# A change to a kernel

A Trainium2 kernel in Tile for eight cores. Each change is traced through the code before it is run; then its result is given, and at the end why.

## The inputs

From the reference program:

~~~python
kernel_name = 'mk_xattn_ffn_d1_seqx_r4_71cc5c'
~~~

The reference program's inputs, by name, type and shape, before any split over the cores:

~~~text
x: bfloat16 [4, 1024, 256]
ctx_768: bfloat16 [4, 64, 192]
L0_xattn_Wq: bfloat16 [256, 1024]
L0_xattn_Wk: bfloat16 [192, 1024]
L0_xattn_Wv: bfloat16 [192, 1024]
L0_xattn_Wo: bfloat16 [1024, 256]
L0_xattn_bo: bfloat16 [256]
L0_ffn_gate_w: bfloat16 [8, 256]
L0_ffn_gate_b: bfloat16 [8]
L0_ffn_w1: bfloat16 [8, 256, 352]
L0_ffn_b1: bfloat16 [8, 352]
L0_ffn_w3: bfloat16 [8, 256, 352]
L0_ffn_b3: bfloat16 [8, 352]
L0_ffn_w2: bfloat16 [8, 352, 256]
L0_ffn_b2: bfloat16 [8, 256]
L0_ffn_sw1: bfloat16 [256, 352]
L0_ffn_sb1: bfloat16 [352]
L0_ffn_sw3: bfloat16 [256, 352]
L0_ffn_sb3: bfloat16 [352]
L0_ffn_sw2: bfloat16 [352, 256]
L0_ffn_sb2: bfloat16 [256]
~~~

## The kernel

This version passes the check below.

~~~python
import numpy as np
import ml_dtypes
import concourse.bass as bass
import concourse.tile as tile
from concourse import mybir
from concourse.kernels.custom_comms.mesh import tile_mesh_allgather_device
BF = mybir.dt.bfloat16
F32 = mybir.dt.float32
AF = mybir.ActivationFunctionType
OP = mybir.AluOpType
AX = mybir.AxisListType
D = 256
C = 192
NH = 16
NP = 8
E = 8
HE = 352
NT = 4
TOK = 512
NHALF = 2
HT = NT // NHALF
HTOK = HT * 128
NJ = 25
EPS = 1e-5
def input_shard_spec():
    return {
        "x": (("core_a", "core_b"), "hbm", None),
        "ctx_768": (("core_a", "core_b"), None, None),
    }
def _consts():
    k = np.zeros((128, 176), np.float32)
    k[:, :128] = np.eye(128)
    sel_d = k[:, 128:160].reshape(128, 4, 8)
    sel_d = np.zeros((128, 2, 2, 8), np.float32)
    for g in range(2):
        for s in range(2):
            for c in range(2):
                sel_d[64 * c:64 * c + 64, g, s, 4 * g + 2 * s + c] = 1.0
    k[:, 128:160] = sel_d.reshape(128, 32)
    for i in range(2):
        for p in range(NP):
            k[64 * i + p, 160 + p] = 1.0
            k[64 * i + 8 + p, 160 + p] = 1.0
        for q in range(4):
            k[64 * i + q, 168 + q] = 1.0
        k[64 * i + 8:64 * i + 16, 172] = 1.0
    return k.astype(ml_dtypes.bfloat16)
def kernel(tc, ins, outs):
    nc = tc.nc
    cst_d = nc.inline_tensor(_consts(), name="const_k")
    x_d = ins["x"]
    ctx_d = ins["ctx_768"]
    out = outs[0]
    ENG = mybir.EngineType
    with tc.sbuf_pool(name="wts", bufs=1) as wp, \
            tc.sbuf_pool(name="work", bufs=2) as kp, \
            tc.psum_pool(name="psum", bufs=1) as pp:
        def mm_tile(shape, dtype=F32, name="mm"):
            return pp.tile(shape, dtype, name=name, tag="mm", bufs=7)
        def wt(shape, dtype, name):
            return wp.tile(shape, dtype, name=name)
        ldma = nc.sync.dma_start
        adma = nc.scalar.dma_start
        xs = wt([128, NT, D], BF, "xs")
        cst = wt([128, 176], BF, "cst")
        ident = cst[:, 0:128]
        ctxs = wt([64, C], BF, "ctxs")
        wk = wt([128, 2, 1024], BF, "wk")
        wv = wt([128, 2, 1024], BF, "wv")
        wq = wt([128, 2, 1024], BF, "wq")
        wo = wt([128, NP, D], BF, "wo")
        bob = wt([128, D], BF, "bob")
        gbb = wt([128, E], BF, "gbb")
        gw = wt([8, D], BF, "gw")
        br = wt([64, 128], BF, "br")
        b2x = wt([128, D], BF, "b2x")
        w1s = wt([128, 2, NJ * 128], BF, "w1s")
        w3s = wt([128, 2, NJ * 128], BF, "w3s")
        w2s = wt([128, NJ, D], BF, "w2s")
        ktbd = wt([128, NP, 128], BF, "ktbd")
        epst = wt([128, 1], F32, "epst")
        warm = wt([128, 512], BF, "warm")
        ctxT = wt([128, 2, 64], BF, "ctxT")
        nm = wt([128, NT, 2, 64], BF, "nm")
        rw = wt([128, NT, 2, 64], BF, "rw")
        sel_d = wt([128, 4, 8, 8], BF, "sel_d")
        sel_r = wt([128, NP, 64], BF, "sel_r")
        sel_w = wt([128, 4, 128], BF, "sel_w")
        lom = wt([128, 1], F32, "lom")
        ebase = wt([128, 16], F32, "ebase")
        nhalf = wt([128, 2], F32, "nhalf")
        gT = wt([128, 2, E], BF, "gT")
        bT = wt([128, 64], F32, "bT")
        vT = wt([128, NP, 64], BF, "vT")
        bmat = wt([128, 2, 2, 2, D], BF, "bmat")
        xf = wt([128, NT, D], F32, "x1")
        H2 = range(NHALF)
        xnT = [wt([128, 2, HTOK], BF, "xnT%d" % h) for h in H2]
        xn2T = [wt([128, 2, HTOK], BF, "xn2T%d" % h) for h in H2]
        xloT = [wt([128, 2, HTOK], BF, "xloT%d" % h) for h in H2]
        qT = [wt([128, NP, HTOK], BF, "qT%d" % h) for h in H2]
        mT = [wt([128, HTOK], BF, "mT%d" % h) for h in H2]
        PT = [wt([128, 2, 2, 2, HTOK], BF, "PT%d" % h) for h in H2]
        PN = [wt([128, 2, 2, 2, HTOK], BF, "PN%d" % h) for h in H2]
        rT = [wt([128, HTOK], BF, "rT%d" % h) for h in H2]
        rwT = [wt([128, HTOK], BF, "rwT%d" % h) for h in H2]
        rwB = [wt([128, E, HTOK], BF, "rwB%d" % h) for h in H2]
        every = wp.tile([128, 8, NT * D], BF, name="every")
        mine = wp.tile([128, NT * D], BF, name="mine")
        vcopy = nc.vector.tensor_copy
        acopy = nc.scalar.copy
        xv = x_d[0].rearrange("(p t) d -> p t d", t=NT)
        ldma(out=xs[:, 0:2, :], in_=xv[:, 0:2, :])
        def loads():
            ldma(out=wk[:, 0, :], in_=ins["L0_xattn_Wk"][0:128, :])
            ldma(out=wk[0:64, 1, :], in_=ins["L0_xattn_Wk"][128:192, :])
            ldma(out=xs[:, 2:4, :], in_=xv[:, 2:4, :])
            ldma(out=wq[:], in_=ins["L0_xattn_Wq"].rearrange("(k p) h -> p k h", p=128))
            ldma(out=wv[:, 0, :], in_=ins["L0_xattn_Wv"][0:128, :])
            ldma(out=wv[0:64, 1, :], in_=ins["L0_xattn_Wv"][128:192, :])
            ldma(out=bob[:], in_=ins["L0_xattn_bo"][None, :].to_broadcast([128, D]))
            ldma(out=wo[:], in_=ins["L0_xattn_Wo"].rearrange("(k p) h -> p k h", p=128))
            ldma(out=gbb[:], in_=ins["L0_ffn_gate_b"][None, :].to_broadcast([128, E]))
            ldma(out=gw[:], in_=ins["L0_ffn_gate_w"][:, :])
            ldma(out=w3s[:, :, 2816:3168], in_=ins["L0_ffn_sw3"].rearrange("(k p) h -> p k h", p=128))
            ldma(out=w1s[:, :, 2816:3168], in_=ins["L0_ffn_sw1"].rearrange("(k p) h -> p k h", p=128))
            ldma(out=w2s[:, 22:24, :], in_=ins["L0_ffn_sw2"][0:256, :].rearrange("(k p) h -> p k h", p=128))
            ldma(out=w2s[0:96, 24, :], in_=ins["L0_ffn_sw2"][256:352, :])
            ldma(out=br[0:22, :], in_=ins["L0_ffn_b1"][:, :].flatten().rearrange("(t p) -> t p", p=128))
            ldma(out=br[22:24, :], in_=ins["L0_ffn_sb1"][0:256].rearrange("(t p) -> t p", p=128))
            ldma(out=br[24:25, 0:96], in_=ins["L0_ffn_sb1"][256:352][None, :])
            ldma(out=br[25:47, :], in_=ins["L0_ffn_b3"][:, :].flatten().rearrange("(t p) -> t p", p=128))
            ldma(out=br[47:49, :], in_=ins["L0_ffn_sb3"][0:256].rearrange("(t p) -> t p", p=128))
            ldma(out=br[49:50, 0:96], in_=ins["L0_ffn_sb3"][256:352][None, :])
            w2f = ins["L0_ffn_w2"][:, :, :].rearrange("e h d -> (e h) d").rearrange("(t p) d -> p t d", p=128)
            for e in range(E):
                for (src, dst) in (("L0_ffn_w3", w3s), ("L0_ffn_w1", w1s)):
                    ldma(out=dst[:, :, e * HE:(e + 1) * HE],
                         in_=ins[src][e].rearrange("(k p) h -> p k h", p=128))
                if e % 2 == 1:
                    lo, hi = [(0, 6), (6, 11), (11, 17), (17, 22)][e // 2]
                    ldma(out=w2s[:, lo:hi, :], in_=w2f[:, lo:hi, :])
                if e == 1:
                    for i in range(2):
                        ldma(out=b2x[64 * i:64 * i + 4, :], in_=ins["L0_ffn_b2"][4 * i:4 * i + 4, :])
                    ldma(out=b2x[4:5, :], in_=ins["L0_ffn_sb2"][None, :])
        def transpose(out_ap, in_ap, n):
            nc.tensor.transpose(out_ap, in_ap, ident[0:n, 0:n])
        def warmup(n):
            for _ in range(n):
                pw = mm_tile([128, 512], F32, "pw")
                nc.tensor.matmul(pw[:], lhsT=warm[:, 0:128], rhs=warm[:], start=True, stop=True)
        def proj(w, name):
            ps = mm_tile([128, NP, 64], F32, name)
            for p in range(NP):
                for k in range(2):
                    nc.tensor.matmul(ps[:, p, :], lhsT=w[:, k, p * 128:(p + 1) * 128], rhs=ctxT[:, k, :], start=(k == 0), stop=(k == 1))
            return ps
        class LN:
            def __init__(self, src, name):
                self.src, self.name = src, name
                self.st = kp.tile([128, HT, 6], F32, name=name + "_st")
                self.mv = kp.tile([128, HT, 2], F32, name=name + "_mv")
                self.rs = kp.tile([128, HT], F32, name=name + "_rs")
            def stats(self, t):
                nc.vector.bn_stats(self.st[:, t, :], self.src(t))
            def aggr(self):
                for t in range(HT):
                    nc.vector.bn_aggr(self.mv[:, t, :], self.st[:, t, :])
            def rstd_act(self):
                lv = kp.tile([128, HT], F32, name=self.name + "_lv")
                nc.scalar.activation(lv[:], self.mv[:, :, 1], AF.Ln, bias=epst[:, 0:1])
                nc.scalar.activation(self.rs[:], lv[:], AF.Exp, scale=-0.5)
            def rstd_pool(self):
                ve = kp.tile([128, HT], F32, name=self.name + "_ve")
                nc.vector.tensor_scalar_add(ve[:], self.mv[:, :, 1], EPS)
                nc.gpsimd.tensor_tensor(self.rs[:], ve[:], nhalf[:], OP.pow)
            def norm(self, eng, dst, t):
                eng.tensor_scalar(dst, self.src(t), self.mv[:, t, 0:1], self.rs[:, t:t + 1], OP.subtract, OP.mult)
        def tr(ph, src, t):
            for k in range(2):
                transpose(ph[:, k, t * 128:(t + 1) * 128], src[:, t, k * 128:(k + 1) * 128], 128)
        def q_proj(hf, engs):
            for q in range(4):
                ps = mm_tile([128, 2, HTOK], F32, "psq")
                for i in range(2):
                    p = 2 * q + i
                    for k in range(2):
                        nc.tensor.matmul(ps[:, i, :], lhsT=wq[:, k, p * 128:(p + 1) * 128], rhs=xnT[hf][:, k, :], start=(k == 0), stop=(k == 1))
                engs[q](qT[hf][:, 2 * q:2 * q + 2, :], ps[:])
        def s_max(hf):
            for g in range(2):
                for t in range(HT):
                    ps = mm_tile([128, 4, 2, 64], F32, "pss")
                    for j in range(4):
                        p = 4 * g + j
                        nc.tensor.matmul(ps[:, j], lhsT=qT[hf][:, p, t * 128:(t + 1) * 128], rhs=ktbd[:, p, :], start=True, stop=True)
                    nc.vector.tensor_reduce(nm[:, hf * HT + t, :, 4 * g:4 * g + 4], ps[:].rearrange("p j i k -> p i j k"), AX.X, OP.max, negate=True)
        def m_t(hf):
            pm = mm_tile([128, HTOK], BF, "pm")
            for t in range(HT):
                transpose(pm[:, t * 128:(t + 1) * 128], nm[:, hf * HT + t].rearrange("p i j -> p (i j)"), 128)
            vcopy(mT[hf][:], pm[:])
        def s_t(hf, g):
            ps = [mm_tile([128, 2, HTOK], F32, "pst%d" % i) for i in range(2)]
            for s in range(2):
                for kind in range(2):
                    for c in range(2):
                        for i in range(2):
                            p = 4 * g + 2 * s + c
                            r = slice(64 * i, 64 * i + 64)
                            o = ps[i][64 * c:64 * c + 64, s, :]
                            if kind == 0:
                                nc.tensor.matmul(o, lhsT=sel_r[r, p, :], rhs=mT[hf][r, :], start=True, stop=False)
                            else:
                                nc.tensor.matmul(o, lhsT=ktbd[r, p, r], rhs=qT[hf][r, p, :], start=False, stop=True)
            for i in range(2):
                nc.scalar.activation(PT[hf][:, g, i], ps[i][:], AF.Exp, scale=0.125)
        def den(hf):
            pd = mm_tile([128, HTOK], F32, "pd")
            n = 0
            for g in range(2):
                for s in range(2):
                    for i in range(2):
                        nc.tensor.matmul(pd[64 * i:64 * i + 64, :], lhsT=sel_d[:, 2 * g + s].rearrange("p a b -> p (a b)"), rhs=PT[hf][:, g, i, s, :], start=(n == 0), stop=(n == 3))
                    n += 1
            ld = kp.tile([128, HTOK], F32, name="ld")
            nc.scalar.activation(ld[:], pd[:], AF.Ln)
            r32 = kp.tile([128, HTOK], F32, name="r32")
            nc.scalar.activation(r32[:], ld[:], AF.Exp, scale=-1.0)
            return r32
        def r_split(hf, r32):
            hi = kp.tile([128, HTOK], BF, name="rhi")
            nc.vector.tensor_scalar_mul(hi[:], r32[:], lom[:, 0:1])
            nc.vector.tensor_tensor(rT[hf][:], r32[:], hi[:], OP.subtract)
        def bcast(hf, g):
            ps = [mm_tile([128, 2, HTOK], F32, "psr%d" % i) for i in range(2)]
            for s in range(2):
                for c in range(2):
                    for i in range(2):
                        p = 4 * g + 2 * s + c
                        r = slice(64 * i, 64 * i + 64)
                        nc.tensor.matmul(ps[i][64 * c:64 * c + 64, s, :], lhsT=sel_r[r, p, :], rhs=rT[hf][r, :], start=True, stop=True)
            return ps
        def pn(hf, g, i, ps):
            nc.vector.tensor_tensor(PN[hf][:, g, i], PT[hf][:, g, i], ps[i][:], OP.mult)
        def prep_b(g, engs):
            ps = [mm_tile([128, 2, D], F32, "psb%d" % i) for i in range(2)]
            for s in range(2):
                for c in range(2):
                    for i in range(2):
                        p = 4 * g + 2 * s + c
                        r = slice(64 * i, 64 * i + 64)
                        nc.tensor.matmul(ps[i][64 * c:64 * c + 64, s, :], lhsT=vT[r, p, :], rhs=wo[r, p, :], start=True, stop=True)
            for i in range(2):
                engs[i](bmat[:, g, i], ps[i][:])
        def y_out(hf, t):
            py = mm_tile([128, D], F32, "py")
            n = 0
            for g in range(2):
                for i in range(2):
                    for s in range(2):
                        nc.tensor.matmul(py[:], lhsT=PN[hf][:, g, i, s, t * 128:(t + 1) * 128], rhs=bmat[:, g, i, s, :], start=(n == 0), stop=(n == 7))
                        n += 1
            return py
        def x1_add(hf, t, py):
            nc.vector.tensor_tensor(xf[:, hf * HT + t, :], py[:], xf[:, hf * HT + t, :], OP.add)
        def logits(hf):
            pr = mm_tile([128, HT, E], F32, "pr")
            for t in range(HT):
                for n, (src, k) in enumerate([(xn2T, 0), (xn2T, 1), (xloT, 0), (xloT, 1)]):
                    nc.tensor.matmul(pr[:, t, :], lhsT=src[hf][:, k, t * 128:(t + 1) * 128], rhs=gT[:, k, :], start=(n == 0), stop=(n == 3))
            return pr
        def softmax_in(pr):
            mx = kp.tile([128, HT], F32, name="mx")
            nc.vector.tensor_reduce(mx[:], pr[:], AX.X, OP.max)
            lg = kp.tile([128, HT, E], F32, name="lg")
            nc.vector.tensor_tensor(lg[:], pr[:], mx[:].unsqueeze(2).to_broadcast([128, HT, E]), OP.subtract)
            return lg
        def exp_act(lg):
            ex = kp.tile([128, HT, E], F32, name="ex")
            nc.scalar.activation(ex[:], lg[:], AF.Exp)
            return ex
        def exp_pool(lg):
            ex = kp.tile([128, HT, E], F32, name="ex")
            nc.gpsimd.tensor_tensor(ex[:], ebase[:].rearrange("p (t e) -> p t e", t=HT), lg[:], OP.pow)
            return ex
        def top2(hf, ex):
            sm = kp.tile([128, HT], F32, name="sm")
            nc.vector.reduce_sum(sm[:], ex[:], AX.X)
            ri = kp.tile([128, HT], F32, name="ri")
            nc.vector.reciprocal(ri[:], sm[:])
            sc = kp.tile([128, HT, E], F32, name="sc")
            nc.vector.tensor_tensor(sc[:], ex[:], ri[:].unsqueeze(2).to_broadcast([128, HT, E]), OP.mult)
            bi = kp.tile([128, HT, E], F32, name="bi")
            nc.vector.tensor_tensor(bi[:], sc[:], gbb[:].unsqueeze(1).to_broadcast([128, HT, E]), OP.add)
            m8 = kp.tile([128, HT, 8], F32, name="m8")
            for t in range(HT):
                nc.vector.max(m8[:, t, :], bi[:, t, :])
            for t in range(HT):
                nc.vector.scalar_tensor_tensor(
                    rw[:, hf * HT + t, :, 0:4], bi[:, t, :].rearrange("p (i q) -> p i q", i=2), m8[:, t, 1:2],
                    sc[:, t, :].rearrange("p (i q) -> p i q", i=2), OP.is_ge, OP.mult)
        def rw_t(hf):
            prw = mm_tile([128, HTOK], BF, "prw")
            for t in range(HT):
                transpose(prw[:, t * 128:(t + 1) * 128], rw[:, hf * HT + t].rearrange("p i j -> p (i j)"), 128)
            vcopy(rwT[hf][:], prw[:])
        def rw_b(hf, r2, engs):
            ps = [mm_tile([128, 2, HTOK], F32, "psw%d" % i) for i in range(2)]
            for z in range(2):
                for i in range(2):
                    r = slice(64 * i, 64 * i + 64)
                    nc.tensor.matmul(ps[i][:, z, :], lhsT=sel_w[r, 2 * r2 + z, :], rhs=rwT[hf][r, :], start=True, stop=True)
            for i in range(2):
                e0 = 4 * i + 2 * r2
                engs[i](rwB[hf][:, e0:e0 + 2, :], ps[i][:])
        def hsize(j):
            return 96 if j == 24 else 128
        def ffn_mm(hf, j):
            m, c0 = hsize(j), j * 128
            ab = mm_tile([128, 2, HTOK], F32, "ab")
            for i, w in ((1, w3s), (0, w1s)):
                for k in range(2):
                    nc.tensor.matmul(ab[0:m, i, :], lhsT=w[:, k, c0:c0 + m], rhs=xn2T[hf][:, k, :], start=(k == 0), stop=(k == 1))
            return ab
        def ffn_u(j, ab):
            m = hsize(j)
            u = kp.tile([128, HTOK], BF, name="u", bufs=4)
            nc.scalar.activation(u[0:m], ab[0:m, 1, :], AF.Identity, bias=bT[0:m, 25 + j:26 + j])
            return u
        def ffn_v(j, ab, u):
            m = hsize(j)
            v = kp.tile([128, HTOK], BF, name="v", bufs=6)
            nc.vector.scalar_tensor_tensor(v[0:m], ab[0:m, 0, :], bT[0:m, j:j + 1], u[0:m], OP.add, OP.mult)
            return v
        def ffn_s(j, v):
            m = hsize(j)
            s = kp.tile([128, HTOK], BF, name="s", bufs=14)
            nc.scalar.activation(s[0:m], v[0:m], AF.Silu)
            return s
        acc = {}
        def ffn_w(hf, j, s):
            if j >= 22:
                return s
            c0 = j * 128
            w_ = kp.tile([128, HTOK], BF, name="w", bufs=3)
            p0 = 0
            while p0 < 128:
                e = (c0 + p0) // HE
                p1 = min(128, (e + 1) * HE - c0, 64 if p0 == 32 else 128)
                nc.vector.tensor_tensor(w_[p0:p1], s[p0:p1], rwB[hf][p0:p1, e, :], OP.mult)
                p0 = p1
            return w_
        def ffn_down(hf, j, w_, first, last):
            m = hsize(j)
            if first:
                acc[hf] = pp.tile([128, HT, D], F32, name="py2", tag="acc", bufs=1)
            py = acc[hf]
            for t in range(HT):
                nc.tensor.matmul(py[:, t, :], lhsT=w_[0:m, t * 128:(t + 1) * 128], rhs=w2s[0:m, j, :], start=first and t == 0, stop=last and t == HT - 1, skip_group_check=True)
        def ffn_bias(hf):
            for t in range(HT):
                nc.tensor.matmul(acc[hf][:, t, :], lhsT=rwT[hf][:, t * 128:(t + 1) * 128], rhs=b2x[:], start=False, stop=False, skip_group_check=True)
        def finish(hf):
            h = slice(hf * HT, hf * HT + HT)
            nc.vector.tensor_tensor(mine[:, hf * HT * D:(hf + 1) * HT * D].rearrange("p (t d) -> p t d", t=HT), acc[hf][:], xf[:, h, :], OP.add)
        with tc.manual_schedule(engines={ENG.PE, ENG.Activation, ENG.DVE, ENG.Pool}):
            nc.vector.memset(warm[:], 0.0)
            nc.scalar.preload_act_table_set("natural_log_exp_and_others")
            adma(out=cst[:], in_=cst_d[:, :])
            adma(out=ctxs[:], in_=ctx_d[0])
            nc.vector.memset(epst[:], EPS)
            nc.vector.memset(ctxT[64:128, 1, :], 0.0)
            nc.vector.memset(wk[64:128, 1, :], 0.0)
            nc.gpsimd.memset(ktbd[:], 0.0)
            nc.gpsimd.memset(wv[64:128, 1, :], 0.0)
            nc.gpsimd.memset(br[:], 0.0)
            nc.gpsimd.memset(b2x[:], 0.0)
            nc.gpsimd.memset(nm[:], 0.0)
            nc.gpsimd.memset(rw[:], 0.0)
            nc.gpsimd.memset(rw[:, :, 0, 4:5], 1.0)
            nc.gpsimd.memset(ebase[:], float(np.e))
            nc.gpsimd.memset(nhalf[:], -0.5)
            loads()
            gcopy = nc.gpsimd.tensor_copy
            gcopy(sel_r[:], cst[:, 160:168].unsqueeze(2).to_broadcast([128, NP, 64]))
            gcopy(sel_d[:], cst[:, 128:160].rearrange("p (a j) -> p a j", a=4).unsqueeze(2).to_broadcast([128, 4, 8, 8]))
            gcopy(lom[:], cst[:, 172:173])
            gcopy(sel_w[:], cst[:, 168:172].unsqueeze(2).to_broadcast([128, 4, 128]))
            for hf in H2:
                h = slice(hf * HT, hf * HT + HT)
                nc.gpsimd.tensor_tensor(xf[:, h, :], xs[:, h, :], bob[:].unsqueeze(1).to_broadcast([128, HT, D]), OP.add)
            warmup(7)
            l0 = LN(lambda t: xs[:, t, :], "ln1")
            l1 = LN(lambda t: xs[:, HT + t, :], "ln1b")
            xn0 = kp.tile([128, HT, D], BF, name="xn")
            xn1 = kp.tile([128, HT, D], BF, name="xn")
            l0.stats(0)
            l0.stats(1)
            l0.aggr()
            l0.rstd_act()
            pt = mm_tile([128, 2, 64], BF, "ptc")
            transpose(pt[:, 0, :], ctxs[:, 0:128], 64)
            transpose(pt[0:64, 1, :], ctxs[:, 128:192], 64)
            vcopy(ctxT[:, 0, :], pt[:, 0, :])
            vcopy(ctxT[0:64, 1, :], pt[0:64, 1, :])
            l0.norm(nc.vector, xn0[:, 0, :], 0)
            l0.norm(nc.vector, xn0[:, 1, :], 1)
            warmup(2)
            px = mm_tile([128, 2, HTOK], BF, "px")
            tr(px, xn0, 0)
            tr(px, xn0, 1)
            l1.stats(0)
            vcopy(xnT[0][:], px[:])
            l1.stats(1)
            l1.aggr()
            l1.rstd_act()
            psk = proj(wk, "psk")
            acopy(ktbd[0:64, :, 0:64], psk[0:64, :, :])
            vcopy(ktbd[64:128, :, 64:128], psk[64:128, :, :])
            q_proj(0, [acopy, vcopy, acopy, acopy])
            l1.norm(nc.vector, xn1[:, 0, :], 0)
            l1.norm(nc.vector, xn1[:, 1, :], 1)
            px = mm_tile([128, 2, HTOK], BF, "px")
            tr(px, xn1, 0)
            tr(px, xn1, 1)
            vcopy(xnT[1][:], px[:])
            s_max(0)
            q_proj(1, [acopy] * 4)
            psv = proj(wv, "psv")
            acopy(vT[:], psv[:])
            m_t(0)
            s_t(0, 0)
            s_max_t = None
            s_t(0, 1)
            s_max(1)
            r0 = den(0)
            prep_b(0, [acopy, vcopy])
            m_t(1)
            r_split(0, r0)
            s_t(1, 0)
            b00 = bcast(0, 0)
            b01 = bcast(0, 1)
            for i in range(2):
                pn(0, 0, i, b00)
            s_t(1, 1)
            prep_b(1, [acopy, acopy])
            for i in range(2):
                pn(0, 1, i, b01)
            pg = mm_tile([128, 2, E], BF, "pg")
            for k in range(2):
                transpose(pg[:, k, :], gw[:, k * 128:(k + 1) * 128], 8)
            acopy(gT[:], pg[:])
            pb = mm_tile([128, 64], BF, "pb")
            transpose(pb[:], br[:], 64)
            acopy(bT[:], pb[:])
            r1 = den(1)
            y0 = y_out(0, 0)
            r_split(1, r1)
            b10 = bcast(1, 0)
            pn(1, 0, 0, b10)
            m0 = LN(lambda t: xf[:, t, :], "ln2")
            x1_add(0, 0, y0)
            m0.stats(0)
            y1 = y_out(0, 1)
            pn(1, 0, 1, b10)
            x1_add(0, 1, y1)
            m0.stats(1)
            m0.aggr()
            m0.rstd_act()
            b11 = bcast(1, 1)
            pn(1, 1, 0, b11)
            hi0 = kp.tile([128, HT, D], BF, name="xhi")
            lo0 = kp.tile([128, HT, D], BF, name="xlo")
            xz0 = kp.tile([128, HT, D], F32, name="xn2")
            for t in range(HT):
                m0.norm(nc.vector, hi0[:, t, :], t)
            pn(1, 1, 1, b11)
            for t in range(HT):
                m0.norm(nc.vector, xz0[:, t, :], t)
            nc.gpsimd.tensor_tensor(lo0[:, 0, :], xz0[:, 0, :], hi0[:, 0, :], OP.subtract)
            ph = mm_tile([128, 2, HTOK], BF, "ph")
            tr(ph, hi0, 0)
            tr(ph, hi0, 1)
            acopy(xn2T[0][:], ph[:])
            nc.vector.tensor_tensor(lo0[:, 1, :], xz0[:, 1, :], hi0[:, 1, :], OP.subtract)
            y2 = y_out(1, 0)
            y3 = y_out(1, 1)
            x1_add(1, 0, y2)
            pl = mm_tile([128, 2, HTOK], BF, "pl")
            tr(pl, lo0, 0)
            tr(pl, lo0, 1)
            vcopy(xloT[0][:], pl[:])
            x1_add(1, 1, y3)
            order = [(0, j) for j in [22, 23, 24] + list(range(22))] + [(1, j) for j in list(range(22)) + [22, 23, 24]]
            N = len(order)
            st = [dict() for _ in range(N)]
            def a_stage(n):
                hf, j = order[n]
                st[n]["ab"] = ffn_mm(hf, j)
                st[n]["u"] = ffn_u(j, st[n]["ab"])
            def v_stage(n):
                hf, j = order[n]
                st[n]["v"] = ffn_v(j, st[n]["ab"], st[n]["u"])
            def s_stage(n):
                st[n]["s"] = ffn_s(order[n][1], st[n]["v"])
            def w_stage(n):
                hf, j = order[n]
                st[n]["w"] = ffn_w(hf, j, st[n]["s"])
            def d_stage(n):
                hf, j = order[n]
                k = n % 25
                ffn_down(hf, j, st[n]["w"], k == 0, k == 24)
                if k == 20:
                    ffn_bias(hf)
                if k == 24:
                    finish(hf)
            a_stage(0)
            pr0 = logits(0)
            a_stage(1)
            lg0 = softmax_in(pr0)
            ex0 = exp_act(lg0)
            m1 = LN(lambda t: xf[:, HT + t, :], "ln2")
            v_stage(0)
            v_stage(1)
            s_stage(0)
            top2(0, ex0)
            a_stage(2)
            s_stage(1)
            v_stage(2)
            m1.stats(0)
            a_stage(3)
            s_stage(2)
            rw_t(0)
            w_stage(0)
            d_stage(0)
            v_stage(3)
            m1.stats(1)
            m1.aggr()
            m1.rstd_pool()
            rw_b(0, 0, [acopy, vcopy])
            a_stage(4)
            s_stage(3)
            w_stage(1)
            d_stage(1)
            v_stage(4)
            hi1 = kp.tile([128, HT, D], BF, name="xhi")
            lo1 = kp.tile([128, HT, D], BF, name="xlo")
            xz1 = kp.tile([128, HT, D], F32, name="xn2")
            for t in range(HT):
                m1.norm(nc.gpsimd, xz1[:, t, :], t)
                nc.gpsimd.tensor_copy(hi1[:, t, :], xz1[:, t, :])
            for t in range(HT):
                nc.gpsimd.tensor_tensor(lo1[:, t, :], xz1[:, t, :], hi1[:, t, :], OP.subtract)
            a_stage(5)
            rw_b(0, 1, [acopy, vcopy])
            s_stage(4)
            w_stage(2)
            d_stage(2)
            v_stage(5)
            nd = 3
            hold = {}
            def extra(n):
                if n == 10:
                    p = mm_tile([128, 2, HTOK], BF, "ph")
                    tr(p, hi1, 0)
                    tr(p, hi1, 1)
                    vcopy(xn2T[1][:], p[:])
                elif n == 12:
                    p = mm_tile([128, 2, HTOK], BF, "pl")
                    tr(p, lo1, 0)
                    tr(p, lo1, 1)
                    vcopy(xloT[1][:], p[:])
                elif n == 13:
                    hold["pr"] = logits(1)
                elif n == 14:
                    hold["ex"] = exp_pool(softmax_in(hold["pr"]))
                elif n == 19:
                    top2(1, hold["ex"])
                elif n == 20:
                    rw_t(1)
                elif n == 21:
                    rw_b(1, 0, [acopy, vcopy])
                elif n == 22:
                    rw_b(1, 1, [acopy, vcopy])
            nw = nd
            for n in range(6, N + 5):
                if n < N:
                    a_stage(n)
                if n - 1 < N:
                    s_stage(n - 1)
                dl = 4 if n < N else 3
                while nd <= min(n - dl, nw - 1, N - 1):
                    d_stage(nd)
                    nd += 1
                wl = 3 if n < N else 2
                while nw <= min(n - wl, N - 1):
                    w_stage(nw)
                    nw += 1
                if n < N:
                    v_stage(n)
                extra(n)
            while nd < N:
                d_stage(nd)
                nd += 1
        tile_mesh_allgather_device(tc, every[:], mine[:], "R p f -> S p R f", replica_groups=[list(range(8))])
        of = out[:, :, :].rearrange("b s d -> (b s) d").rearrange("(r p t) d -> p r (t d)", r=8, p=128)
        for g in range(4):
            nc.sync.dma_start(out=of[:, 2 * g:2 * g + 2, :], in_=every[:, 2 * g:2 * g + 2, :])
~~~

## The check

Each version is built for the chip and then run in the instruction-level simulator with its race detector on. The run must end, and the outputs must be finite and agree with the reference within bounds. A version can fail by a data race, a semaphore race, a deadlock, NaN or inf, wrong values, a read of memory that it has not written, or a refusal by the build. The simulator fills memory that was never written with NaN and refuses most reads of bytes that still belong to an earlier tile. Tile gives a tile its slot at its first write; tiles of one tag take their slots in the order in which the code first writes them, while other ready work may be reordered; a deadlock over slots is found when the kernel is built. The race detector takes semaphore waits and drains, with what follows from them, as order. Queue order serves between TensorE's matmuls and transposes, except in the row-tile case below; on another engine it does not order a compute instruction's write after an earlier compute instruction's read, whatever the distance. It also counts as data races, when nothing orders them, two engines on one PSUM bank and 32-partition quadrant, reads included; two matmuls from different row tiles of one tiling mode into one bank and quadrant; and two Pool instructions in which different Q7 cores both read or both write the same 16 partitions, the cores being counted from each operand's start partition. A wait on an engine's compute instruction covers its earlier compute instructions. Most reads of SBUF or PSUM bytes last written under another tensor's name are refused, padding included.

## Change 1, to the kernel above

~~~diff
--- before.py
+++ after.py
@@ -3,7 +3,7 @@
 import concourse.bass as bass
 import concourse.tile as tile
 from concourse import mybir
-from concourse.kernels.custom_comms.mesh import tile_mesh_allgather_device
+from concourse.libnrt import get_dma_mask_from_physical, logical_to_physical_core_id, PhysicalAddress
 BF = mybir.dt.bfloat16
 F32 = mybir.dt.float32
 AF = mybir.ActivationFunctionType
@@ -22,6 +22,7 @@
 HTOK = HT * 128
 NJ = 25
 EPS = 1e-5
+NARM = 128
 def input_shard_spec():
     return {
         "x": (("core_a", "core_b"), "hbm", None),
@@ -365,7 +366,28 @@
         def finish(hf):
             h = slice(hf * HT, hf * HT + HT)
             nc.vector.tensor_tensor(mine[:, hf * HT * D:(hf + 1) * HT * D].rearrange("p (t d) -> p t d", t=HT), acc[hf][:], xf[:, h, :], OP.add)
-        with tc.manual_schedule(engines={ENG.PE, ENG.Activation, ENG.DVE, ENG.Pool}):
+        of = out[:, :, :].rearrange("b s d -> (b s) d").rearrange("(r p t) d -> p r (t d)", r=8, p=128)
+        def gather(hf):
+            cols = slice(hf * HT * D, (hf + 1) * HT * D)
+            for arm in tc.SwitchCoreId(engines=[ENG.Pool], n=NARM):
+                rank = arm.logical % 8
+                base = arm.logical - rank
+                dst = PhysicalAddress.from_phys(logical_to_physical_core_id(base, arm.node_id_4), node_id=arm.node_id_4)
+                if rank:
+                    cc.remote_dma(every[:, rank, cols], mine[:, cols], remote_sem=cc.sems[hf],
+                                  pid=dst.pnc, routing_id=dst.rid,
+                                  dma_engine_mask=get_dma_mask_from_physical(arm.pa.phys, dst.phys))
+                else:
+                    cc.wait_entry_barrier(synchronizes=[])
+                    total = 0
+                    for r in range(1, 8):
+                        src = logical_to_physical_core_id(base + r, arm.node_id_4)
+                        total += get_dma_mask_from_physical(src, dst.phys).bit_count()
+                    cc.wait_inc(cc.sems[hf], total, acquire=[every[:, :, cols]])
+            nc.sync.dma_start(out=of[:, 1:8, cols], in_=every[:, 1:8, cols])
+            nc.sync.dma_start(out=of[:, 0, cols], in_=mine[:, cols])
+        with tc.collective(replica_groups=[list(range(8))], shared_outs=[every[:]], sems=2) as cc, \
+                tc.manual_schedule(engines={ENG.PE, ENG.Activation, ENG.DVE, ENG.Pool}):
             nc.vector.memset(warm[:], 0.0)
             nc.scalar.preload_act_table_set("natural_log_exp_and_others")
             adma(out=cst[:], in_=cst_d[:, :])
@@ -516,6 +538,7 @@
                     ffn_bias(hf)
                 if k == 24:
                     finish(hf)
+                    gather(hf)
             a_stage(0)
             pr0 = logits(0)
             a_stage(1)
@@ -604,7 +627,3 @@
             while nd < N:
                 d_stage(nd)
                 nd += 1
-        tile_mesh_allgather_device(tc, every[:], mine[:], "R p f -> S p R f", replica_groups=[list(range(8))])
-        of = out[:, :, :].rearrange("b s d -> (b s) d").rearrange("(r p t) d -> p r (t d)", r=8, p=128)
-        for g in range(4):
-            nc.sync.dma_start(out=of[:, 2 * g:2 * g + 2, :], in_=every[:, 2 * g:2 * g + 2, :])
~~~

### Trace

1. The diff, hunk by hunk.
 - Imports: `tile_mesh_allgather_device` goes; `get_dma_mask_from_physical`, `logical_to_physical_core_id` and `PhysicalAddress` come in.
 - Constant: `NARM = 128`.
 - After `finish`: `of` moves up and `gather(hf)` is added. It touches `every`, `mine`, `out`, `cc.sems[hf]`, the Pool queue and the sync DMA queue.
 - The schedule is wrapped in `tc.collective(..., shared_outs=[every[:]], sems=2) as cc`.
 - `d_stage`: `gather(hf)` follows `finish(hf)` at `k == 24`.
 - Tail: the allgather and the four output DMAs from `every` are removed.
 No pool, tag, shape or PSUM tile changes, so there is no space sum to form.

2. Shapes. `cols` is 0:512 for half 0 and 512:1024 for half 1 (HT*D = 2*256). `mine[:, cols]` is [128, 512] and `every[:, rank, cols]` is [128, 512], both BF. `of` is [128, 8, 1024]; `of[:, 1:8, cols]` is [128, 7, 512] and matches its source. `of[:, 0, cols]` is [128, 512] and matches `mine[:, cols]`. The token mapping `(r p t)` agrees with `xv`'s `(p t)` and with `finish`'s `(t d)` columns. The shapes close.

3. When does each half call `gather`? `order` has N = 50. `n % 25 == 24` holds at n = 24 and n = 49. For n < N, `nd` runs to n - 4, so `d_stage(24)` comes at loop trip 28. `d_stage(49)` comes at the end. Thus `gather(0)` is traced after `finish(0)`, and `gather(1)` after `finish(1)`.

4. Can rank 0's wait on Pool block later Pool work that some peer needs? The last Pool compute is `exp_pool` in `extra(14)`, at trip 14. The lo1 and hi1 work is before trip 6. Trip 28 therefore has no Pool compute behind it except `gather(1)`. Nonzero ranks send from their own `mine` and do not wait for rank 0's data in any printed line. No cycle appears in these lines.

5. Is the source ready, and can it be overwritten? `finish(0)` on VectorE writes columns 0:512 of `mine`, and the `remote_dma` reads the same columns under the same name. Tile draws that dependence. `finish(1)` writes 512:1024, which is disjoint, so the second half cannot overwrite a transfer in flight. The `mine` output DMA only reads. This closes by the column ranges.

6. Do semaphore counts agree? Each sender uses the mask from `(arm.pa.phys, dst.phys)`. Rank 0 sums `bit_count()` of the masks from `(src, dst.phys)` for r = 1..7. The same function is called with the same pair of cores, and the two halves use `cc.sems[0]` and `cc.sems[1]`. No increment of half 1 can satisfy the wait of half 0. The Trainium skill's DMA page says an increment arrives once per participating engine after that engine's data, and that two DMAs in flight must not fill one count early. Here the wait is for all seven together, so early completions of one sender do not release it. It rests on each mask bit giving one increment, which the unseen helper decides.

7. Entry order. Only the `rank == 0` arm has `cc.wait_entry_barrier(synchronizes=[])`; the sending arms have no printed wait for rank 0's readiness. Can a write land before rank 0 has entered? Whether `remote_dma` waits for the peers' ready signal itself is inside the collective object, and its lines are left out. `every` on rank 0 is written by nothing else, so an early data landing would meet no local writer. The semaphore side remains open and gives no finding.

8. Read of `every` on rank 0. The arm's `wait_inc(..., acquire=[every[:, :, cols]])` precedes `nc.sync.dma_start(out=of[:, 1:8, cols], in_=every[:, 1:8, cols])`. Slots 1 to 7 have arrived by then, under that name. Slot 0 of `every` is not filled, and `of[:, 0, cols]` comes from `mine` instead. Rank 0 gets the full output. This closes for rank 0.

9. Read of `every` on ranks 1 to 7. The two output DMAs stand outside the `for arm` loop, so every core issues them. Take rank 3, half 0. Its arm sends `mine[:, 0:512]` to `dst`, which is built from `base`, rank 0's physical core. The destination `every[:, 3, cols]` lies in rank 0's SBUF. Who writes rank 3's own `every[:, 1:8, 0:512]`? No printed line does: every sender addresses `base`, there is no memset of `every`, and the removed `tile_mesh_allgather_device` was the only writer on all cores. Rank 3 then runs the sync DMA that reads those 128 x 7 x 512 elements.

10. Could anything excuse that read? The `acquire` declares `every` only in the rank 0 arm, and a declaration writes no bytes on rank 3. `every` has its own name in the `bufs=1` pool, so no earlier data of that name is left there. Under the stated rule the bytes hold NaN and have never been written. Unless the read is refused, the same DMA puts them into rank 3's `out`.

11. The other output DMA on rank 3 writes `mine` to `of[:, 0, cols]`, the place of rank 0's tokens. Finite but wrong data would stand there on ranks 1 to 7. The version before had every core write all eight slots from a full `every`. If only rank 0's output is examined, and reads on other cores are not refused, both faults stay invisible; the printed lines do not settle which cores are compared.

12. DRAM hazards. The halves write disjoint columns of `of`, and slot 0 is disjoint from slots 1 to 7. No two writes overlap. Engine legality: the remote transfer and the sync copies touch SBUF and DRAM only, with no PSUM operand.

13. Weighing. The data path into rank 0 holds: source columns, counts and the acquire all agree. The riskiest new access is the unconditional read of `every[:, 1:8, cols]`, which on ranks 1 to 7 has no writer on any schedule. It precedes the wrong slot 0 contents in rank and would show as an unwritten read, or as NaN in those cores' outputs. The readiness of senders is only possible as a fault. The forecast is a failure by a read of never-written memory, with real doubt because a check confined to rank 0 would let the change pass.

Verdict before the run: it reads memory that it has not written, or goes out of bounds (chance of passing: 42 in 100).

### Result

The version read memory that it had not written, or went out of bounds.

~~~text
concourse.bass_interp.WorkerFailure: Worker process crashed during simulation: 3 (exit code 1), 4 (exit code 1), 7 (exit code 1)
Worker 3 raised RuntimeError: Attempt to read data for sbuf tensor every_155 (id: 58) accessed memory that's uninitialized
(The other workers' errors are in this exception's `raised`, and on stderr.)
~~~

## Trying a fix

Steps 9 and 10 found this fault. Worker 3 reads its own "every_155", which is `every`: its arm only sends to the core built from `base`, yet `out=of[:, 1:8, cols]` is issued outside the arms. Workers 4 and 7 also crashed. The repair must confine both output DMAs to the gathering rank.

~~~diff
--- before.py
+++ after.py
@@ -385,6 +385,6 @@
                         total += get_dma_mask_from_physical(src, dst.phys).bit_count()
                     cc.wait_inc(cc.sems[hf], total, acquire=[every[:, :, cols]])
-            nc.sync.dma_start(out=of[:, 1:8, cols], in_=every[:, 1:8, cols])
-            nc.sync.dma_start(out=of[:, 0, cols], in_=mine[:, cols])
+                    nc.gpsimd.dma_start(out=of[:, 1:8, cols], in_=every[:, 1:8, cols])
+                    nc.gpsimd.dma_start(out=of[:, 0, cols], in_=mine[:, cols])
         with tc.collective(replica_groups=[list(range(8))], shared_outs=[every[:]], sems=2) as cc, \
                 tc.manual_schedule(engines={ENG.PE, ENG.Activation, ENG.DVE, ENG.Pool}):
~~~

Only the rank 0 arm now reads `every`, after that arm's announced count, and slots 1 to 7 have all arrived by then. The switch names Pool alone, so the copies move to the Pool queue; no Pool compute follows trip 28. Ranks 1 to 7 write no output, which fails if the check compares every core. The entry barrier, called once per half, and the senders' unseen ordering are further risks. Chance of passing: 62 in 100.

The patched version passed the check.

The run confirms that the unwritten read is gone and that this check accepts ranks 1 to 7 writing no `out`; the patched version was not run on a chip. The patch cures the fault and keeps the split gather to rank 0. It gives up the output copies on the sync queue, which now share the Pool queue with the next `gather`. Letting the senders fill `every` on all cores would be another place to mend. The sentence that the repair must confine both output DMAs is too strict: only the copy from `every` reads unwritten bytes. The copy from `mine` reads bytes that each core wrote, and confining it keeps ranks 1 to 7 from storing their own tokens in slot 0.

## Why change 1 failed

The deciding rule, that unwritten bytes may as a rule not be read, comes from the check and the message. Before the change `tile_mesh_allgather_device` filled `every` on all cores ahead of the output DMAs. A wait alone could not replace it: a dependent after the join waits for the largest total of the arms, but a wait fills no bytes.

A chip would copy whatever its SBUF held into those cores' `out`, by the code; whether anyone consumes that output is not shown.

The trace in hindsight. The forecast before the run of change 1 was right, and steps 9 and 10 decided it.

Step 4 is false if "rank 0's wait on Pool" means `cc.wait_inc`: by default that call only declares the coming count, executes nothing and holds no engine; later accesses of the `acquire` buffers wait. Its finding of no cycle stands.

Steps 6 and 7 rested on unseen helper lines. The patched version leaves the mask arithmetic and the entry barrier as they were, so neither fails this check. Step 11's wrong slot 0 on the other ranks is gone, since that DMA now runs only on rank 0. Step 13's doubt is settled in two parts: reads on other workers are refused, while an `out` that those cores leave unwritten is accepted.

To carry over. When an all-core gather becomes a gather to one rank, check for every read of the gathered buffer that its bytes are written on each core that runs the read. Code after the per-core switch also runs on cores that nobody sends to; such a read belongs in the receiving rank's arm unless something fills the buffer on the other cores.
